# Routing scores: 32x32 Vector block transposes from PSUM in place of the TensorE transpose path, with related reordering on the Scalar, Vector and Tensor engines

A Trainium2 kernel in raw Bass, reviewed for correctness before it was run.

## The reference

~~~python
import numpy as np
import jax
import jax.numpy as jnp
def _softmax(x, axis=-1):
    return jax.nn.softmax(x, axis=axis)
def _gelu(x):
    return jax.nn.gelu(x, approximate=True)
def _silu(x):
    return jax.nn.silu(x)
def _sigmoid(x):
    return jax.nn.sigmoid(x)
def _layernorm(x, axis=-1, eps=1e-05):
    m = jnp.mean(x, axis=axis, keepdims=True)
    v = jnp.var(x, axis=axis, keepdims=True)
    return (x - m) / jnp.sqrt(v + eps)
def _scatter_add(tgt, idx, src, axis=0):
    return tgt.at[idx].add(src)
def _segment_sum(src, seg, n):
    return jax.ops.segment_sum(src, seg, n)
kernel_name = 'mk_adaln_ffn_d1_seqx_r4_4272a4'
def setup_inputs(seed: int=0):
    np.random.seed(seed)
    _w = jnp.asarray
    def _rec_inputs():
        import jax
        import jax.numpy as jnp
        _rk = jax.random.key(seed)
        x = -0.000125 + 0.9999 * jax.random.normal(jax.random.fold_in(_rk, 1), (128, 64, 1024), jnp.float32)
        _lenS = 64 - jax.random.randint(jax.random.fold_in(_rk, 7), (128,), 0, max(1, 64 // 4) + 1, jnp.int32)
        _lenS2 = 64 - jax.random.randint(jax.random.fold_in(_rk, 8), (128,), 0, max(1, 64 // 4) + 1, jnp.int32)
        cond_128 = 0.0061147 + 1.02565 * jax.random.normal(jax.random.fold_in(_rk, 11), (128, 128), jnp.float32)
        return (x, cond_128)
    x, cond_128 = _rec_inputs()
    def _L0_cond_setup():
        import jax, jax.numpy as jnp
        import numpy as np
        K = 8
        T = 1.0
        D_EMBD = 128
        IN_C = 64
        OUT_C = 64
        BS = 32
        H = 1024
        HID = 128
        key = jax.random.key(seed)
        ks = jax.random.split(key, 10)
        s = lambda fan_in: 1.0 / np.sqrt(fan_in)
        return {'x': jax.random.normal(ks[0], (BS, IN_C, H), dtype=jnp.float32), 'embedding': jax.random.normal(ks[1], (BS, D_EMBD), dtype=jnp.float32), 'W0': jax.random.normal(ks[2], (D_EMBD, HID), dtype=jnp.float32) * s(D_EMBD), 'b0': jnp.zeros((HID,), dtype=jnp.float32), 'W1': jax.random.normal(ks[3], (HID, HID), dtype=jnp.float32) * s(HID), 'b1': jnp.zeros((HID,), dtype=jnp.float32), 'W2': jax.random.normal(ks[4], (HID, K), dtype=jnp.float32) * s(HID), 'b2': jnp.zeros((K,), dtype=jnp.float32), 'weight': jax.random.normal(ks[5], (K, OUT_C, IN_C, 1), dtype=jnp.float32) * s(IN_C), 'bias_k': jax.random.normal(ks[6], (K, OUT_C), dtype=jnp.float32) * 0.1}
    _L0_cond_all = _L0_cond_setup()
    _L0_cond_in = {k: v for k, v in _L0_cond_all.items() if k in ('W0', 'b0', 'W1', 'b1', 'W2', 'b2', 'weight', 'bias_k')}
    del _L0_cond_all
    def _L0_ffn_setup():
        import jax, jax.numpy as jnp
        import numpy as np
        K_TOP = 8
        key = jax.random.key(seed)
        k1, k2, k3 = jax.random.split(key, 3)
        B, S, H, E = (4, 1024, 1024, 64)
        hidden_states = jax.random.normal(k1, (B, S, H), dtype=jnp.float32)
        router_weight = jax.random.normal(k2, (E, H), dtype=jnp.float32)
        router_bias = jnp.zeros((E,), dtype=jnp.float32)
        expert_bias = jax.random.normal(k3, (E, H), dtype=jnp.float32) * 0.1
        return {'hidden_states': hidden_states, 'router_weight': router_weight, 'router_bias': router_bias, 'expert_bias': expert_bias}
    _L0_ffn_all = _L0_ffn_setup()
    _L0_ffn_in = {k: v for k, v in _L0_ffn_all.items() if k in ('router_weight', 'router_bias', 'expert_bias')}
    del _L0_ffn_all
    return {'x': x, 'cond_128': cond_128, 'L0_cond_W0': _L0_cond_in['W0'], 'L0_cond_b0': _L0_cond_in['b0'], 'L0_cond_W1': _L0_cond_in['W1'], 'L0_cond_b1': _L0_cond_in['b1'], 'L0_cond_W2': _L0_cond_in['W2'], 'L0_cond_b2': _L0_cond_in['b2'], 'L0_cond_weight': _L0_cond_in['weight'], 'L0_cond_bias_k': _L0_cond_in['bias_k'], 'L0_ffn_router_weight': _L0_ffn_in['router_weight'], 'L0_ffn_router_bias': _L0_ffn_in['router_bias'], 'L0_ffn_expert_bias': _L0_ffn_in['expert_bias']}
def reference(x, cond_128, L0_cond_W0, L0_cond_b0, L0_cond_W1, L0_cond_b1, L0_cond_W2, L0_cond_b2, L0_cond_weight, L0_cond_bias_k, L0_ffn_router_weight, L0_ffn_router_bias, L0_ffn_expert_bias):
    import jax
    import jax.numpy as jnp
    def _L0_cond_ref(x, embedding, W0, b0, W1, b1, W2, b2, weight, bias_k):
        import jax, jax.numpy as jnp
        import numpy as np
        K = 8
        T = 1.0
        D_EMBD = 128
        IN_C = 64
        OUT_C = 64
        BS = 32
        H = 1024
        HID = 128
        h = jax.nn.gelu(embedding @ W0 + b0, approximate=False)
        h = jax.nn.gelu(h @ W1 + b1, approximate=False)
        att = jax.nn.softmax((h @ W2 + b2) / T, axis=-1)
        agg_w = jnp.einsum('bk,koi->boi', att, weight[..., 0])
        agg_b = att @ bias_k
        out = jnp.einsum('boi,bih->boh', agg_w, x) + agg_b[:, :, None]
        return out
    def _L0_ffn_ref(hidden_states, router_weight, router_bias, expert_bias):
        import jax, jax.numpy as jnp
        import numpy as np
        K_TOP = 8
        B, S, H = hidden_states.shape
        E = router_weight.shape[0]
        T = B * S
        flat = hidden_states.reshape(T, H)
        logits = jnp.einsum('th,eh->te', flat, router_weight) + router_bias
        scores = jax.nn.softmax(logits, axis=-1)
        topk_w, topk_idx = jax.lax.top_k(scores, K_TOP)
        w_sum = topk_w.sum(axis=-1, keepdims=True)
        w_dense = jnp.zeros((T, E), dtype=scores.dtype).at[jnp.arange(T)[:, None], topk_idx].add(topk_w)
        bias_mix = jnp.einsum('te,eh->th', w_dense, expert_bias)
        out = flat * w_sum + bias_mix
        return out.reshape(B, S, H)
    x = x + _L0_ffn_ref(_L0_cond_ref(x, cond_128, L0_cond_W0, L0_cond_b0, L0_cond_W1, L0_cond_b1, L0_cond_W2, L0_cond_b2, L0_cond_weight, L0_cond_bias_k), L0_ffn_router_weight, L0_ffn_router_bias, L0_ffn_expert_bias)
    return x
_drawn_inputs = setup_inputs
def setup_inputs(seed=0):
    import zlib
    import numpy as np
    out = dict(_drawn_inputs(seed))
    spreads = {'L0_cond_b0': (0.0, 0.524),
     'L0_cond_b1': (0.0, 0.291),
     'L0_cond_b2': (0.0, 0.278),
     'L0_ffn_router_bias': (0.0, 2.0)}
    factors = {}
    for name, (base, spread) in spreads.items():
        noise = np.random.default_rng([zlib.crc32(name.encode()), seed]).standard_normal(out[name].shape)
        drawn = base * np.exp(spread * noise) if base else spread * noise
        out[name] = jnp.asarray(drawn.astype(out[name].dtype))
    for name, factor in factors.items():
        out[name] = (out[name] * factor).astype(out[name].dtype)
    return out
~~~

## The kernel before

This version passed the check below.

~~~python
import concourse.bass as bass
from concourse import mybir
from contextlib import ExitStack
import itertools
FP32 = mybir.dt.float32
ALU = mybir.AluOpType
ACT = mybir.ActivationFunctionType
AX = mybir.AxisListType
P = 128
Q = 32
B, C, H = 128, 64, 1024
K = 8
NE = 64
TOP = 8
D = 128
PAIR = P // C
NJ = B // PAIR
GT = 4
NG = NJ // GT
TILE = P * H
HC = H // P
BANK = 512
HH = H // BANK
UNITS = GT * HH
CU = BANK // P
OS = 8
GS = C // OS
SLOTS = 2 * GT
STEADY = 4
AHEAD = 4
STEPS = 10
def adaln_ffn_kernel(nc, x, cond, w0, b0, w1, b1, w2, b2, weight, bias_k, router, router_bias, expert_bias, out):
    x_tiles = x.rearrange("b c h -> (b c) h").rearrange("(j p) h -> j p h", p=P)
    x_flat, out_flat = x.rearrange("b c h -> (b c h)"), out.rearrange("b c h -> (b c h)")
    w_koi = weight.rearrange("k o i u -> k o (i u)")
    def tile_at(flat, start):
        return flat[bass.ds(start, TILE)].rearrange("(p h) -> p h", p=P)
    ctx = ExitStack()
    with ctx:
        def sb(name, shape):
            return ctx.enter_context(nc.sbuf_tensor(name, shape, FP32))
        def bank(name):
            return ctx.enter_context(nc.psum_tensor(name, [P, BANK], FP32))
        def sem(name):
            return ctx.enter_context(nc.semaphore(name))
        x_sb = sb("x_sb", [P, SLOTS, H])
        xe_sb = sb("xe_sb", [P, GT, PAIR, H])
        xT_sb = sb("xT_sb", [P, HC, GT * P])
        out_sb = sb("out_sb", [P, GT, H])
        zT_sb = sb("zT_sb", [P, PAIR * P])
        z_sb = sb("z_sb", [P, GT + 1, NE])
        at_blocks = sb("at_blocks", [P, GT, P])
        logit_bias = sb("logit_bias", [P, GT, NE])
        logits = sb("logits", [P, GT, NE])
        shifted = sb("shifted", [P, GT, NE])
        expd = sb("expd", [P, GT, NE])
        rest = sb("rest", [P, GT, NE])
        kept = sb("kept", [P, GT, NE])
        row_max = sb("row_max", [P, GT])
        top8 = sb("top8", [P, GT, TOP])
        sums = sb("sums", [P, 2, GT])
        inv_sums = sb("inv_sums", [P, 2, GT])
        w_sum = sb("w_sum", [P, 2, GT])
        out_bias = sb("out_bias", [P, 2, GT])
        w_inv_top = sb("w_inv_top", [C, GT, PAIR])
        diagonals = sb("diagonals", [C, GT, PAIR, C])
        shares = sb("shares", [P, GT, NE])
        mixT_sb = sb("mixT_sb", [P, 2, GT, P])
        aT_all = sb("aT_all", [P, NJ, C])
        aT_top = sb("aT_top", [C, NJ, PAIR, C])
        ab_all = sb("ab_all", [P, NJ])
        rT_sb = sb("rT_sb", [P, HC, NE])
        r_sum = sb("r_sum", [P, NE])
        rb_sb = sb("rb_sb", [P, NE])
        ident = sb("ident", [P, P])
        ones = sb("ones", [P, P])
        act_warm = sb("act_warm", [P, 1])
        own_half = sb("own_half", [P, PAIR])
        own_slice = sb("own_slice", [P, OS])
        cond_sb = sb("cond_sb", [B, D])
        condT_sb = sb("condT_sb", [D, B])
        w0_sb, w1_sb, w2_sb = sb("w0_sb", [D, D]), sb("w1_sb", [D, D]), sb("w2_sb", [D, K])
        b0_sb, b1_sb, b2_sb = sb("b0_sb", [D, 1]), sb("b1_sb", [D, 1]), sb("b2_sb", [B, K])
        h1T_sb, h2T_sb = sb("h1T_sb", [D, B]), sb("h2T_sb", [D, B])
        att_logits, att_shifted, att_exp = sb("att_logits", [B, K]), sb("att_shifted", [B, K]), sb("att_exp", [B, K])
        att_max, att_total, att_inv = sb("att_max", [B, 1]), sb("att_total", [B, 1]), sb("att_inv", [B, 1])
        att_wide = sb("att_wide", [B, PAIR, K, OS])
        att_diag = sb("att_diag", [P, OS, NJ])
        router_sb = sb("router_sb", [NE, H])
        w_rows = sb("w_rows", [P, GS, PAIR, C])
        bias_rows = sb("bias_rows", [P, PAIR, C])
        xT_ps = [bank("xT_ps0"), bank("xT_ps1")]
        out_ps = [bank("out_ps0"), bank("out_ps1")]
        zT_ps, z_ps, logit_ps, net_ps = bank("zT_ps"), bank("z_ps"), bank("logit_ps"), bank("net_ps")
        condT_ps, h1_ps, h2_ps, att_ps = net_ps[:, 0:B], net_ps[:, B:2 * B], net_ps[:, 2 * B:3 * B], net_ps[:, 3 * B:3 * B + K]
        rT_ps, r_sum_ps = z_ps[:, 0:HC * NE], z_ps[:, 0:HC * NE]
        attT_ps, ab_ps = logit_ps[:, 0:B], logit_ps[:, B:B + NJ]
        net_loaded = [sem(f"net_loaded{layer}") for layer in range(3)]
        mats_loaded = sem("mats_loaded")
        router_loaded = sem("router_loaded")
        experts_loaded = sem("experts_loaded")
        x_loaded = [sem(f"x_loaded{s}") for s in range(SLOTS)]
        stored = [sem(f"stored{k}") for k in range(GT)]
        consts_set = sem("consts_set")
        zeros_set = sem("zeros_set")
        net_pe = sem("net_pe")
        net_act = sem("net_act")
        net_dve = sem("net_dve")
        rT_done, rT_kept = sem("rT_done"), sem("rT_kept")
        r_sum_done, r_sum_kept = sem("r_sum_done"), sem("r_sum_kept")
        dve_consts = sem("dve_consts")
        ab_done, ab_kept = sem("ab_done"), sem("ab_kept")
        aT_done = sem("aT_done")
        aT_kept_act, aT_kept_dve = sem("aT_kept_act"), sem("aT_kept_dve")
        aT_top_ready = sem("aT_top_ready")
        xT_done, xT_kept = sem("xT_done"), sem("xT_kept")
        zT_done, zT_kept = sem("zT_done"), sem("zT_kept")
        z_done, z_kept = sem("z_done"), sem("z_kept")
        logits_done = sem("logits_done")
        blocks_ready, logit_bias_ready = sem("blocks_ready"), sem("logit_bias_ready")
        shifted_ready, exp_ready = sem("shifted_ready"), sem("exp_ready")
        out_bias_ready = sem("out_bias_ready")
        w_inv_ready, diagonals_ready = sem("w_inv_ready"), sem("diagonals_ready")
        mixT_ready = sem("mixT_ready")
        chain = sem("chain")
        logit_bias_scaled = sem("logit_bias_scaled")
        xe_ready = sem("xe_ready")
        out_done = sem("out_done")
        out_kept = sem("out_kept")
        def iterations(eng, body, first=1, last=NG):
            for g in range(first, STEADY):
                body(g, g % 2)
            with eng.Fori(0, (last - STEADY) // 2) as n:
                for parity in range(2):
                    body(2 * n + (STEADY + parity), parity, n)
            for g in range(last, NG + 2):
                body(g, g % 2)
        def loads(g, parity, n, older=0):
            return (g - older) // 2 + 1 if n is None else n + STEADY // 2 + 1 - (older if parity == 0 else 0)
        def stages(g, n):
            return (True, True, True) if n is not None else (g < NG, 1 <= g <= NG, 2 <= g)
        def aT_slice(s):
            return aT_all[:].rearrange("p j (a s) -> p a j s", s=GS)[:, :, :, s]
        block = ctx.enter_context(nc.Block())
        @block.sync
        def _(sp):
            def load_x(s):
                sp.dma_start(x_sb[:, s, :], x_tiles[s]).then_inc(x_loaded[s], 16)
            sp.dma_start(cond_sb[:], cond).then_inc(net_loaded[0], 16)
            sp.dma_start(w0_sb[:], w0).then_inc(net_loaded[0], 16)
            sp.dma_start(b0_sb[:], b0.unsqueeze(1)).then_inc(net_loaded[0], 16)
            sp.dma_start(w1_sb[:], w1).then_inc(net_loaded[1], 16)
            sp.dma_start(b1_sb[:], b1.unsqueeze(1)).then_inc(net_loaded[1], 16)
            sp.dma_start(w2_sb[:], w2).then_inc(net_loaded[2], 16)
            sp.dma_start(b2_sb[:], b2.partition_broadcast(B)).then_inc(net_loaded[2], 16)
            load_x(0)
            sp.dma_start(router_sb[:], router).then_inc(router_loaded, 16)
            sp.dma_start(rb_sb[:], router_bias.partition_broadcast(P)).then_inc(router_loaded, 16)
            for s in range(1, SLOTS):
                load_x(s)
            for k in range(GT):
                for p in range(PAIR):
                    sp.dma_start(xe_sb[C:P, k, p, :], expert_bias).then_inc(experts_loaded, 16)
            def early(value):
                register = sp.alloc_register(f"early{next(names)}")
                sp.reg_mov(register, value)
                return sp.snap(register, min_val=0, max_val=UNITS * NG)
            names = itertools.count()
            def body(g, parity, n=None):
                transposing, _, putting_out = stages(g, n)
                load_at = [GT * TILE * (g + 1) + TILE * k for k in range(GT)]
                store_at = [GT * TILE * (g - 2) + TILE * k for k in range(GT)]
                slot_free = [GT * (g - 1) + k + 1 for k in range(GT)]
                kept = [UNITS * (g - 2) + HH * (k + 1) for k in range(GT)]
                if n is not None:
                    kept = [early(v) for v in kept]
                for k in range(GT):
                    if n is not None or (transposing and 1 <= g <= NG - 2):
                        s = (1 - parity) * GT + k
                        sp.wait_ge(xe_ready, slot_free[k])
                        if n is None and g == 1:
                            sp.wait_ge(xT_done, HH * (k + 1))
                        sp.dma_start(x_sb[:, s, :], tile_at(x_flat, load_at[k])).then_inc(x_loaded[s], 16)
                    if putting_out:
                        if n is None and g == NG + 1 and k == GT - 1:
                            halves = tile_at(out_flat, store_at[k]).rearrange("p (h n) -> h p n", h=HH)
                            for h in range(HH):
                                sp.wait_ge(out_kept, kept[k] - HH + h + 1)
                                sp.dma_start(halves[h], out_sb[:, k, BANK * h:BANK * h + BANK]).then_inc(stored[k], 16)
                            continue
                        sp.wait_ge(out_kept, kept[k])
                        sp.dma_start(tile_at(out_flat, store_at[k]), out_sb[:, k, :]).then_inc(stored[k], 16)
            iterations(sp, body, last=NG - 2)
            for k in range(GT):
                sp.wait_ge(stored[k], 16 * (NG + (HH - 1 if k == GT - 1 else 0)))
        @block.gpsimd
        def _(pool):
            pool.memset(ident[:], 0.0).then_inc(consts_set, 1)
            pool.wait_ge(consts_set, 1)
            pool.affine_select(out=ident[:], in_=ident[:], compare_op=ALU.not_equal, fill=1.0, base=0,
                               pattern=[[-1, P]], channel_multiplier=1).then_inc(consts_set, 1)
            pool.memset(ones[:], 1.0).then_inc(consts_set, 1)
            pool.wait_ge(zeros_set, 1)
            for p in range(PAIR):
                rows = slice(C * p, C * p + C)
                pool.dma_start(w_rows[rows, :, p, :], w_koi.rearrange("k (s g) i -> (k s) g i", g=GS)).then_inc(mats_loaded, 16)
                pool.dma_start(bias_rows[rows, p, :],
                               bias_k.unsqueeze(1).to_broadcast([K, OS, C])).then_inc(mats_loaded, 16)
            pool.wait_ge(r_sum_kept, 1)
            pool.wait_ge(router_loaded, 32)
            pool.wait_ge(ab_kept, 1)
            pool.wait_ge(aT_kept_act, GS // 2)
            pool.wait_ge(aT_kept_dve, GS // 2)
            pool.wait_ge(dve_consts, 2)
            def body(g, parity, n=None):
                _, routing, _ = stages(g, n)
                if not routing:
                    return
                q = g - 1
                if n is not None or q >= 1:
                    pool.wait_ge(logits_done, q)
                pool.tensor_tensor(at_blocks[:].rearrange("p k (a c) -> p k a c", a=PAIR),
                                   aT_all[:, bass.ds(GT * q, GT), :].unsqueeze(2).to_broadcast([P, GT, PAIR, C]),
                                   own_half[:].unsqueeze(1).unsqueeze(3).to_broadcast([P, GT, PAIR, C]),
                                   ALU.mult).then_inc(blocks_ready, 1)
                if n is not None or q >= 1:
                    pool.wait_ge(shifted_ready, q)
                pool.tensor_tensor(logit_bias[:], ab_all[:, bass.ds(GT * q, GT)].unsqueeze(2).to_broadcast([P, GT, NE]),
                                   r_sum[:].unsqueeze(1).to_broadcast([P, GT, NE]), ALU.mult).then_inc(logit_bias_scaled, 1)
                pool.wait_ge(logit_bias_scaled, q + 1)
                pool.tensor_tensor(logit_bias[:], logit_bias[:], rb_sb[:].unsqueeze(1).to_broadcast([P, GT, NE]),
                                   ALU.add).then_inc(logit_bias_ready, 1)
                pool.wait_ge(w_inv_ready, q + 1)
                if n is not None or q >= 1:
                    pool.wait_ge(mixT_ready, q)
                pool.tensor_tensor(diagonals[:].rearrange("i k a o -> i (k a) o"),
                                   ident[0:C, 0:C].unsqueeze(1).to_broadcast([C, GT * PAIR, C]),
                                   w_inv_top[:].rearrange("i k a -> i (k a)").unsqueeze(2).to_broadcast([C, GT * PAIR, C]),
                                   ALU.mult).then_inc(diagonals_ready, 1)
            iterations(pool, body)
        @block.scalar
        def _(act):
            def keep_xT(g, u):
                act.wait_ge(xT_done, UNITS * g + u + 1)
                k, h = u // HH, u % HH
                nc.scalar.activation(xT_sb[:, CU * h:CU * h + CU, P * k:P * k + P],
                                     xT_ps[h][:].rearrange("p (c t) -> p c t", c=CU), ACT.Copy).then_inc(xT_kept, 1)
            def keep_out(g, parity, u, n):
                q, k, h = g - 2, u // HH, u % HH
                if h == 0 and (n is not None or q >= 1):
                    act.wait_ge(stored[k], 16 * q)
                if u == 0:
                    act.wait_ge(out_bias_ready, q + 1)
                act.wait_ge(out_done, UNITS * q + u + 1)
                nc.scalar.activation(out_sb[:, k, BANK * h:BANK * h + BANK], out_ps[h][:], ACT.Identity,
                                     bias=out_bias[:, parity, k:k + 1], scale=w_sum[:, parity, k:k + 1]).then_inc(out_kept, 1)
            def keep_z(g):
                act.wait_ge(z_done, g)
                nc.scalar.activation(z_sb[:, 0:GT, :], z_ps[:, 0:GT * NE].rearrange("p (m e) -> p m e", m=GT),
                                     ACT.Copy).then_inc(z_kept, 1)
            def keep_zT(g):
                act.wait_ge(zT_done, g)
                nc.scalar.activation(zT_sb[:], zT_ps[:, 0:PAIR * P], ACT.Copy).then_inc(zT_kept, 1)
            def exponentials(g):
                act.wait_ge(shifted_ready, g)
                nc.scalar.activation(expd[:], shifted[:], ACT.Exp).then_inc(exp_ready, 1)
            def body(g, parity, n=None):
                transposing, routing, putting_out = stages(g, n)
                ahead = AHEAD if n is None and g == 2 else 0
                if routing and not ahead:
                    keep_zT(g)
                for u in range(UNITS + 1):
                    if transposing and ahead <= u < UNITS:
                        keep_xT(g, u)
                    if routing and u == 1:
                        keep_z(g)
                    if putting_out and u >= 1:
                        keep_out(g, parity, u - 1, n)
                    if routing and u == 2:
                        exponentials(g)
            act.wait_ge(consts_set, 3)
            nc.scalar.activation(act_warm[:], ones[:, 0:1], ACT.Gelu)
            act.wait_ge(net_pe, 1)
            nc.scalar.activation(condT_sb[:], condT_ps, ACT.Copy).then_inc(net_act, 1)
            act.wait_ge(net_loaded[0], 48)
            act.wait_ge(net_pe, 2)
            nc.scalar.activation(h1T_sb[:], h1_ps, ACT.Gelu, bias=b0_sb[:, 0:1]).then_inc(net_act, 1)
            act.wait_ge(net_loaded[1], 32)
            act.wait_ge(net_pe, 3)
            nc.scalar.activation(h2T_sb[:], h2_ps, ACT.Gelu, bias=b1_sb[:, 0:1]).then_inc(net_act, 1)
            nc.scalar.activation(act_warm[:], ones[:, 0:1], ACT.Exp)
            act.wait_ge(net_dve, 3)
            nc.scalar.activation(att_exp[:], att_shifted[:], ACT.Exp).then_inc(net_act, 1)
            for u in range(0, 2 * HH):
                keep_xT(0, u)
            for s in range(GS):
                if s % 2 == 0:
                    act.wait_ge(aT_done, s + 1)
                    nc.scalar.activation(aT_slice(s), out_ps[0][:].rearrange("p (a j) -> p a j", a=OS),
                                         ACT.Copy).then_inc(aT_kept_act, 1)
                if s + 2 * HH < UNITS:
                    keep_xT(0, s + 2 * HH)
            keep_zT(1)
            for u in range(UNITS):
                keep_xT(1, u)
                if u == 1:
                    keep_z(1)
                if u == 5:
                    exponentials(1)
            keep_zT(2)
            for u in range(AHEAD):
                keep_xT(2, u)
            iterations(act, body, first=2)
        @block.vector
        def _(dve):
            def copy_x(q, parity, k, x_loads):
                s = parity * GT + k
                dve.wait_ge(x_loaded[s], 16 * x_loads)
                if type(q) is not int or q >= 1:
                    dve.wait_ge(out_done, UNITS * (q - 1) + HH * (k + 1))
                for p in range(PAIR):
                    last = nc.vector.tensor_copy(xe_sb[0:C, k, p, :], x_sb[C * p:C * p + C, s, :])
                last.then_inc(xe_ready, 1)
            for p in range(PAIR):
                rows = slice(C * p, C * p + C)
                nc.vector.memset(bias_rows[rows, 1 - p, :], 0.0)
                last = nc.vector.memset(w_rows[rows, :, 1 - p, :], 0.0)
            last.then_inc(zeros_set, 1)
            nc.vector.memset(z_sb[:, GT, :], 0.0).then_inc(zeros_set, 1)
            dve.wait_ge(consts_set, 2)
            nc.vector.tensor_reduce(own_slice[:], ident[:].rearrange("p (q s) -> p s q", s=OS), AX.X, ALU.add).then_inc(dve_consts, 1)
            nc.vector.tensor_reduce(own_half[:], ident[:].rearrange("p (a c) -> p a c", a=PAIR), AX.X, ALU.add).then_inc(dve_consts, 1)
            dve.wait_ge(net_loaded[2], 32)
            dve.wait_ge(net_pe, 4)
            nc.vector.tensor_tensor(att_logits[:], att_ps, b2_sb[:], ALU.add).then_inc(net_dve, 1)
            dve.wait_ge(net_dve, 1)
            nc.vector.tensor_reduce(att_max[:], att_logits[:], AX.X, ALU.max).then_inc(net_dve, 1)
            dve.wait_ge(net_dve, 2)
            nc.vector.tensor_scalar(att_shifted[:], att_logits[:], att_max[:, 0:1], None, ALU.subtract).then_inc(net_dve, 1)
            dve.wait_ge(net_act, 4)
            nc.vector.tensor_reduce(att_total[:], att_exp[:], AX.X, ALU.add).then_inc(net_dve, 1)
            dve.wait_ge(net_dve, 4)
            nc.vector.reciprocal(att_inv[:], att_total[:]).then_inc(net_dve, 1)
            dve.wait_ge(net_dve, 5)
            nc.vector.tensor_scalar(att_wide[:].rearrange("b p k s -> b p (k s)").rearrange("b p (k s) -> b p k s", k=K),
                                    att_exp[:].unsqueeze(1).unsqueeze(3).to_broadcast([B, PAIR, K, OS]),
                                    att_inv[:, 0:1], None, ALU.mult).then_inc(net_dve, 1)
            dve.wait_ge(dve_consts, 1)
            dve.wait_ge(net_pe, 5)
            for p in range(PAIR):
                rows = slice(C * p, C * p + C)
                mine = attT_ps[rows].rearrange("r (j p) -> r p j", p=PAIR)[:, p, :]
                nc.vector.tensor_tensor(att_diag[rows], mine.unsqueeze(1).to_broadcast([C, OS, NJ]),
                                        own_slice[rows].unsqueeze(2).to_broadcast([C, OS, NJ]), ALU.mult).then_inc(net_dve, 1)
            dve.wait_ge(rT_done, 1)
            nc.vector.tensor_copy(rT_sb[:], rT_ps.rearrange("p (c e) -> p c e", c=HC)).then_inc(rT_kept, 1)
            dve.wait_ge(ab_done, 1)
            nc.vector.tensor_copy(ab_all[:], ab_ps).then_inc(ab_kept, 1)
            for s in range(1, GS, 2):
                dve.wait_ge(aT_done, s + 1)
                nc.vector.tensor_copy(aT_slice(s), out_ps[1][:].rearrange("p (a j) -> p a j", a=OS)).then_inc(aT_kept_dve, 1)
                copy_x(0, 0, s // 2, 1)
            dve.wait_ge(r_sum_done, 1)
            nc.vector.tensor_reduce(r_sum[:], r_sum_ps.rearrange("p (c e) -> p e c", c=HC), AX.X, ALU.add).then_inc(r_sum_kept, 1)
            dve.wait_ge(aT_kept_act, GS // 2)
            dve.wait_ge(aT_kept_dve, GS // 2)
            for p in range(PAIR):
                nc.vector.tensor_copy(aT_top[:, :, p, :], aT_all[C * p:C * p + C]).then_inc(aT_top_ready, 1)
            dve.wait_ge(aT_top_ready, PAIR)
            dve.wait_ge(ab_kept, 1)
            def body(g, parity, n=None):
                transposing, routing, putting_out = stages(g, n)
                if not routing:
                    return
                q, q_parity, q_loads = g - 1, 1 - parity, loads(g, parity, n, older=1)
                def step(m):
                    dve.wait_ge(chain, STEPS * q + m)
                dve.wait_ge(logit_bias_ready, q + 1)
                dve.wait_ge(logits_done, q + 1)
                nc.vector.tensor_tensor(logits[:], logit_ps[:].rearrange("p (k n) -> p k n", k=GT)[:, :, 0:NE],
                                        logit_bias[:], ALU.add).then_inc(chain, 1)
                step(1)
                nc.vector.tensor_reduce(row_max[:], logits[:], AX.X, ALU.max).then_inc(chain, 1)
                step(2)
                nc.vector.tensor_tensor(shifted[:], logits[:], row_max[:].unsqueeze(2).to_broadcast([P, GT, NE]),
                                        ALU.subtract).then_inc(shifted_ready, 1)
                if putting_out:
                    copy_x(q, q_parity, 0, q_loads)
                dve.wait_ge(exp_ready, q + 1)
                nc.vector.tensor_reduce(sums[:, 0, :], expd[:], AX.X, ALU.add).then_inc(chain, 1)
                for k in range(GT):
                    last = nc.vector.max(top8[:, k, :], expd[:, k, :])
                last.then_inc(chain, 1)
                step(4)
                nc.vector.tensor_reduce(sums[:, 1, :], top8[:], AX.X, ALU.add).then_inc(chain, 1)
                for k in range(GT):
                    last = nc.vector.match_replace(rest[:, k, :], top8[:, k, :], expd[:, k, :], 0.0)
                last.then_inc(chain, 1)
                step(5)
                nc.vector.reciprocal(inv_sums[:], sums[:]).then_inc(chain, 1)
                step(6)
                nc.vector.tensor_tensor(kept[:], expd[:], rest[:], ALU.subtract).then_inc(chain, 1)
                step(7)
                for p in range(PAIR):
                    rows = slice(C * p, C * p + C)
                    last = nc.vector.tensor_tensor(w_inv_top[:, :, p], sums[rows, 0, :], inv_sums[rows, 1, :], ALU.mult)
                last.then_inc(w_inv_ready, 1)
                nc.vector.tensor_tensor(w_sum[:, q_parity, :], sums[:, 1, :], inv_sums[:, 0, :], ALU.mult).then_inc(chain, 1)
                step(8)
                nc.vector.tensor_tensor(shares[:], kept[:], inv_sums[:, 1, :].unsqueeze(2).to_broadcast([P, GT, NE]),
                                        ALU.mult).then_inc(chain, 1)
                step(9)
                nc.vector.tensor_tensor(out_bias[:, q_parity, :], w_sum[:, q_parity, :], ab_all[:, bass.ds(GT * q, GT)],
                                        ALU.mult).then_inc(out_bias_ready, 1)
                early = range(1, GT - 1) if transposing and putting_out else range(0)
                late = range(GT - 1 if transposing else 1, GT) if putting_out else range(0)
                for k in early:
                    copy_x(q, q_parity, k, q_loads)
                step(10)
                for row in range(0, P, Q):
                    for col in range(0, NE, Q):
                        nc.vector.transpose(mixT_sb[C + col:C + col + Q, q_parity, :, row:row + Q],
                                            shares[row:row + Q, :, col:col + Q])
                dve.wait_ge(diagonals_ready, q + 1)
                nc.vector.tensor_tensor(mixT_sb[0:C, q_parity].rearrange("i k r -> i (k r)"),
                                        aT_top[:, bass.ds(GT * q, GT), :, :].rearrange("i k a o -> i (k a o)"),
                                        diagonals[:].rearrange("i k a o -> i (k a o)"), ALU.add).then_inc(mixT_ready, 1)
                for k in late:
                    copy_x(q, q_parity, k, q_loads)
            iterations(dve, body)
        @block.tensor
        def _(pe):
            def transpose_x(g, parity, u, x_loads, n=None):
                k, h = u // HH, u % HH
                if h == 0:
                    pe.wait_ge(x_loaded[parity * GT + k], 16 * x_loads)
                if n is not None or UNITS * g + u >= HH:
                    pe.wait_ge(xT_kept, UNITS * g + u - HH + 1)
                for c in range(CU):
                    last = nc.tensor.transpose(xT_ps[h][:, P * c:P * c + P],
                                               x_sb[:, parity * GT + k, P * (CU * h + c):P * (CU * h + c + 1)], ident[:])
                last.then_inc(xT_done, 1)
            def make_zT(g):
                pe.wait_ge(xT_kept, UNITS * g + UNITS)
                for c in range(HC):
                    for s in range(2):
                        last = nc.tensor.matmul(zT_ps[NE * s:NE * s + NE, 0:PAIR * P], rT_sb[:, c, :],
                                                xT_sb[:, c, PAIR * P * s:PAIR * P * (s + 1)], start=(c == 0), stop=(c == HC - 1))
                last.then_inc(zT_done, 1)
            def make_z(g):
                pe.wait_ge(zT_kept, g)
                for m in range(2):
                    last = nc.tensor.transpose(z_ps[:, P * m:P * m + P], zT_sb[:, P * m:P * m + P], ident[:])
                last.then_inc(z_done, 1)
            def make_logits(g):
                pe.wait_ge(blocks_ready, g)
                pe.wait_ge(z_kept, g)
                for k in range(GT):
                    m = 2 * (k % 2) + k // 2
                    last = nc.tensor.matmul(logit_ps[:, P * k:P * k + P], at_blocks[:, k, :],
                                            z_sb[:, m:m + 2, :].rearrange("p m e -> p (m e)"), start=True, stop=True)
                last.then_inc(logits_done, 1)
            def make_out(g, parity, u, n):
                q, k, h = g - 2, u // HH, u % HH
                if u == 0:
                    pe.wait_ge(mixT_ready, q + 1)
                if h == 0:
                    pe.wait_ge(xe_ready, GT * q + k + 1)
                if n is not None or UNITS * q + u >= HH:
                    pe.wait_ge(out_kept, UNITS * q + u - HH + 1)
                for p in range(PAIR):
                    last = nc.tensor.matmul(out_ps[h][C * p:C * p + C, :], mixT_sb[:, parity, k, C * p:C * p + C],
                                            xe_sb[:, k, p, BANK * h:BANK * h + BANK], start=True, stop=True)
                last.then_inc(out_done, 1)
            def body(g, parity, n=None):
                transposing, routing, putting_out = stages(g, n)
                x_loads = loads(g, parity, n)
                ahead = AHEAD if n is None and g == 2 else 0
                for u in range(UNITS + 1):
                    if transposing and ahead <= u < UNITS:
                        transpose_x(g, parity, u, x_loads, n)
                    if routing and u == 1:
                        make_z(g)
                    if routing and u == 2:
                        make_logits(g)
                    if putting_out and u >= 1:
                        make_out(g, parity, u - 1, n)
                if transposing:
                    make_zT(g)
            pe.wait_ge(consts_set, 2)
            pe.wait_ge(net_loaded[0], 48)
            nc.tensor.transpose(condT_ps, cond_sb[:], ident[:]).then_inc(net_pe, 1)
            pe.wait_ge(net_act, 1)
            nc.tensor.matmul(h1_ps, w0_sb[:], condT_sb[:], start=True, stop=True).then_inc(net_pe, 1)
            pe.wait_ge(net_loaded[1], 32)
            pe.wait_ge(net_act, 2)
            nc.tensor.matmul(h2_ps, w1_sb[:], h1T_sb[:], start=True, stop=True).then_inc(net_pe, 1)
            pe.wait_ge(net_loaded[2], 32)
            pe.wait_ge(net_act, 3)
            nc.tensor.matmul(att_ps, h2T_sb[:], w2_sb[:], start=True, stop=True).then_inc(net_pe, 1)
            for u in range(0, HH):
                transpose_x(0, 0, u, 1)
            pe.wait_ge(net_dve, 6)
            nc.tensor.transpose(attT_ps, att_wide[:].rearrange("b p k s -> b (p k s)"), ident[:]).then_inc(net_pe, 1)
            pe.wait_ge(router_loaded, 32)
            for c in range(HC):
                last = nc.tensor.transpose(rT_ps[:, NE * c:NE * c + NE], router_sb[:, P * c:P * c + P], ident[0:NE, 0:NE])
            last.then_inc(rT_done, 1)
            for u in range(HH, 2 * HH):
                transpose_x(0, 0, u, 1)
            pe.wait_ge(net_dve, 8)
            pe.wait_ge(mats_loaded, 16 * 2 * PAIR)
            nc.tensor.matmul(ab_ps, bias_rows[:].rearrange("p a o -> p (a o)"), att_diag[:, 0, :], start=True, stop=True).then_inc(ab_done, 1)
            for s in range(GS):
                if s >= 2:
                    pe.wait_ge((aT_kept_act, aT_kept_dve)[s % 2], s // 2)
                nc.tensor.matmul(out_ps[s % 2][:], w_rows[:, s, :, :].rearrange("p a i -> p (a i)"),
                                 att_diag[:].rearrange("p a j -> p (a j)"), start=True, stop=True).then_inc(aT_done, 1)
                if s + 2 * HH < UNITS:
                    transpose_x(0, 0, s + 2 * HH, 1)
            pe.wait_ge(rT_kept, 1)
            pe.wait_ge(consts_set, 3)
            nc.tensor.matmul(r_sum_ps, ones[:], rT_sb[:].rearrange("p c e -> p (c e)"), start=True, stop=True).then_inc(r_sum_done, 1)
            make_zT(0)
            pe.wait_ge(r_sum_kept, 1)
            pe.wait_ge(aT_kept_act, GS // 2)
            pe.wait_ge(aT_kept_dve, GS // 2)
            pe.wait_ge(zeros_set, 2)
            for u in range(UNITS):
                transpose_x(1, 1, u, 1)
                if u == 1:
                    make_z(1)
                if u == 3:
                    make_logits(1)
            make_zT(1)
            for u in range(AHEAD):
                transpose_x(2, 0, u, 2)
            pe.wait_ge(experts_loaded, 16 * GT * PAIR)
            iterations(pe, body, first=2)
_INS = ['x', 'cond_128', 'L0_cond_W0', 'L0_cond_b0', 'L0_cond_W1', 'L0_cond_b1', 'L0_cond_W2', 'L0_cond_b2',
        'L0_cond_weight', 'L0_cond_bias_k', 'L0_ffn_router_weight', 'L0_ffn_router_bias', 'L0_ffn_expert_bias']
_OUTS = [((B, C, H), 'float32')]
def kernel(**inputs):
    import numpy as _np
    import concourse.bacc as _bacc
    from concourse import mybir as _mybir
    from concourse.bass_utils import run_bass_kernel_spmd as _run
    nc = _bacc.Bacc("TRN2", target_bir_lowering=False, num_devices=1)
    arrays, args = {}, []
    for name in _INS:
        a = _np.ascontiguousarray(inputs[name])
        arrays[f"in_{name}_dram"] = a
        args.append(nc.dram_tensor(f"in_{name}_dram", a.shape, _mybir.dt.from_np(a.dtype), kind="ExternalInput").ap())
    for i, (shape, dtype) in enumerate(_OUTS):
        dt = _mybir.dt.from_np(_np.dtype(dtype))
        args.append(nc.dram_tensor(f"out_{i}_dram", shape, dt, kind="ExternalOutput").ap())
    adaln_ffn_kernel(nc, *args)
    r = _run(nc, [arrays], core_ids=[0])
    got = tuple(r.results[0][f"out_{i}_dram"] for i in range(len(_OUTS)))
    return got[0]
~~~

## The change

The change shortens the path from the router product to the logits. The Vector engine transposes `zT_ps` in 32x32 blocks straight into `z_sb`, replacing a Scalar copy, two TensorE transposes and a second Scalar copy. `z_sb` now holds the tiles in natural order, so the logit matmuls index it by `k`. The logits and exponentials move a little later in each trip to give the Vector engine time, and Scalar takes over half of the one-off `aT_top` copy.

~~~diff
--- before.py
+++ after.py
@@ -46,9 +46,8 @@
         x_sb = sb("x_sb", [P, SLOTS, H])
         xe_sb = sb("xe_sb", [P, GT, PAIR, H])
         xT_sb = sb("xT_sb", [P, HC, GT * P])
         out_sb = sb("out_sb", [P, GT, H])
-        zT_sb = sb("zT_sb", [P, PAIR * P])
         z_sb = sb("z_sb", [P, GT + 1, NE])
         at_blocks = sb("at_blocks", [P, GT, P])
         logit_bias = sb("logit_bias", [P, GT, NE])
         logits = sb("logits", [P, GT, NE])
@@ -90,11 +89,11 @@
         w_rows = sb("w_rows", [P, GS, PAIR, C])
         bias_rows = sb("bias_rows", [P, PAIR, C])
         xT_ps = [bank("xT_ps0"), bank("xT_ps1")]
         out_ps = [bank("out_ps0"), bank("out_ps1")]
-        zT_ps, z_ps, logit_ps, net_ps = bank("zT_ps"), bank("z_ps"), bank("logit_ps"), bank("net_ps")
+        zT_ps, r_ps, logit_ps, net_ps = bank("zT_ps"), bank("r_ps"), bank("logit_ps"), bank("net_ps")
         condT_ps, h1_ps, h2_ps, att_ps = net_ps[:, 0:B], net_ps[:, B:2 * B], net_ps[:, 2 * B:3 * B], net_ps[:, 3 * B:3 * B + K]
-        rT_ps, r_sum_ps = z_ps[:, 0:HC * NE], z_ps[:, 0:HC * NE]
+        rT_ps, r_sum_ps = r_ps[:, 0:HC * NE], r_ps[:, 0:HC * NE]
         attT_ps, ab_ps = logit_ps[:, 0:B], logit_ps[:, B:B + NJ]
         net_loaded = [sem(f"net_loaded{layer}") for layer in range(3)]
         mats_loaded = sem("mats_loaded")
         router_loaded = sem("router_loaded")
@@ -113,10 +112,9 @@
         aT_done = sem("aT_done")
         aT_kept_act, aT_kept_dve = sem("aT_kept_act"), sem("aT_kept_dve")
         aT_top_ready = sem("aT_top_ready")
         xT_done, xT_kept = sem("xT_done"), sem("xT_kept")
-        zT_done, zT_kept = sem("zT_done"), sem("zT_kept")
-        z_done, z_kept = sem("z_done"), sem("z_kept")
+        zT_done, z_ready = sem("zT_done"), sem("z_ready")
         logits_done = sem("logits_done")
         blocks_ready, logit_bias_ready = sem("blocks_ready"), sem("logit_bias_ready")
         shifted_ready, exp_ready = sem("shifted_ready"), sem("exp_ready")
         out_bias_ready = sem("out_bias_ready")
@@ -240,8 +238,10 @@
             iterations(pool, body)
         @block.scalar
         def _(act):
             def keep_xT(g, u):
+                if u == 0 and (type(g) is not int or g >= 1):
+                    act.wait_ge(zT_done, g)
                 act.wait_ge(xT_done, UNITS * g + u + 1)
                 k, h = u // HH, u % HH
                 nc.scalar.activation(xT_sb[:, CU * h:CU * h + CU, P * k:P * k + P],
                                      xT_ps[h][:].rearrange("p (c t) -> p c t", c=CU), ACT.Copy).then_inc(xT_kept, 1)
@@ -253,31 +253,20 @@
                     act.wait_ge(out_bias_ready, q + 1)
                 act.wait_ge(out_done, UNITS * q + u + 1)
                 nc.scalar.activation(out_sb[:, k, BANK * h:BANK * h + BANK], out_ps[h][:], ACT.Identity,
                                      bias=out_bias[:, parity, k:k + 1], scale=w_sum[:, parity, k:k + 1]).then_inc(out_kept, 1)
-            def keep_z(g):
-                act.wait_ge(z_done, g)
-                nc.scalar.activation(z_sb[:, 0:GT, :], z_ps[:, 0:GT * NE].rearrange("p (m e) -> p m e", m=GT),
-                                     ACT.Copy).then_inc(z_kept, 1)
-            def keep_zT(g):
-                act.wait_ge(zT_done, g)
-                nc.scalar.activation(zT_sb[:], zT_ps[:, 0:PAIR * P], ACT.Copy).then_inc(zT_kept, 1)
             def exponentials(g):
                 act.wait_ge(shifted_ready, g)
                 nc.scalar.activation(expd[:], shifted[:], ACT.Exp).then_inc(exp_ready, 1)
             def body(g, parity, n=None):
                 transposing, routing, putting_out = stages(g, n)
                 ahead = AHEAD if n is None and g == 2 else 0
-                if routing and not ahead:
-                    keep_zT(g)
                 for u in range(UNITS + 1):
                     if transposing and ahead <= u < UNITS:
                         keep_xT(g, u)
-                    if routing and u == 1:
-                        keep_z(g)
                     if putting_out and u >= 1:
                         keep_out(g, parity, u - 1, n)
-                    if routing and u == 2:
+                    if routing and u == 3:
                         exponentials(g)
             act.wait_ge(consts_set, 3)
             nc.scalar.activation(act_warm[:], ones[:, 0:1], ACT.Gelu)
             act.wait_ge(net_pe, 1)
@@ -299,16 +288,15 @@
                     nc.scalar.activation(aT_slice(s), out_ps[0][:].rearrange("p (a j) -> p a j", a=OS),
                                          ACT.Copy).then_inc(aT_kept_act, 1)
                 if s + 2 * HH < UNITS:
                     keep_xT(0, s + 2 * HH)
-            keep_zT(1)
+            act.wait_ge(aT_kept_act, GS // 2)
+            act.wait_ge(aT_kept_dve, GS // 2)
+            nc.scalar.activation(aT_top[:, :, 1, :], aT_all[C:P], ACT.Copy).then_inc(aT_top_ready, 1)
             for u in range(UNITS):
                 keep_xT(1, u)
-                if u == 1:
-                    keep_z(1)
                 if u == 5:
                     exponentials(1)
-            keep_zT(2)
             for u in range(AHEAD):
                 keep_xT(2, u)
             iterations(act, body, first=2)
         @block.vector
@@ -363,10 +351,9 @@
             dve.wait_ge(r_sum_done, 1)
             nc.vector.tensor_reduce(r_sum[:], r_sum_ps.rearrange("p (c e) -> p e c", c=HC), AX.X, ALU.add).then_inc(r_sum_kept, 1)
             dve.wait_ge(aT_kept_act, GS // 2)
             dve.wait_ge(aT_kept_dve, GS // 2)
-            for p in range(PAIR):
-                nc.vector.tensor_copy(aT_top[:, :, p, :], aT_all[C * p:C * p + C]).then_inc(aT_top_ready, 1)
+            nc.vector.tensor_copy(aT_top[:, :, 0, :], aT_all[0:C]).then_inc(aT_top_ready, 1)
             dve.wait_ge(aT_top_ready, PAIR)
             dve.wait_ge(ab_kept, 1)
             def body(g, parity, n=None):
                 transposing, routing, putting_out = stages(g, n)
@@ -374,8 +361,16 @@
                     return
                 q, q_parity, q_loads = g - 1, 1 - parity, loads(g, parity, n, older=1)
                 def step(m):
                     dve.wait_ge(chain, STEPS * q + m)
+                dve.wait_ge(zT_done, q + 1)
+                for s in range(2):
+                    for col in range(0, NE, Q):
+                        for row in range(0, P, Q):
+                            last = nc.vector.transpose(z_sb[row:row + Q, 2 * s:2 * s + 2, col:col + Q],
+                                                       zT_ps[NE * s + col:NE * s + col + Q, 0:2 * P].rearrange(
+                                                           "e (k r) -> e k r", k=2)[:, :, row:row + Q])
+                last.then_inc(z_ready, 1)
                 dve.wait_ge(logit_bias_ready, q + 1)
                 dve.wait_ge(logits_done, q + 1)
                 nc.vector.tensor_tensor(logits[:], logit_ps[:].rearrange("p (k n) -> p k n", k=GT)[:, :, 0:NE],
                                         logit_bias[:], ALU.add).then_inc(chain, 1)
@@ -446,20 +441,14 @@
                     for s in range(2):
                         last = nc.tensor.matmul(zT_ps[NE * s:NE * s + NE, 0:PAIR * P], rT_sb[:, c, :],
                                                 xT_sb[:, c, PAIR * P * s:PAIR * P * (s + 1)], start=(c == 0), stop=(c == HC - 1))
                 last.then_inc(zT_done, 1)
-            def make_z(g):
-                pe.wait_ge(zT_kept, g)
-                for m in range(2):
-                    last = nc.tensor.transpose(z_ps[:, P * m:P * m + P], zT_sb[:, P * m:P * m + P], ident[:])
-                last.then_inc(z_done, 1)
             def make_logits(g):
                 pe.wait_ge(blocks_ready, g)
-                pe.wait_ge(z_kept, g)
+                pe.wait_ge(z_ready, g)
                 for k in range(GT):
-                    m = 2 * (k % 2) + k // 2
                     last = nc.tensor.matmul(logit_ps[:, P * k:P * k + P], at_blocks[:, k, :],
-                                            z_sb[:, m:m + 2, :].rearrange("p m e -> p (m e)"), start=True, stop=True)
+                                            z_sb[:, k:k + 2, :].rearrange("p k e -> p (k e)"), start=True, stop=True)
                 last.then_inc(logits_done, 1)
             def make_out(g, parity, u, n):
                 q, k, h = g - 2, u // HH, u % HH
                 if u == 0:
@@ -478,11 +467,9 @@
                 ahead = AHEAD if n is None and g == 2 else 0
                 for u in range(UNITS + 1):
                     if transposing and ahead <= u < UNITS:
                         transpose_x(g, parity, u, x_loads, n)
-                    if routing and u == 1:
-                        make_z(g)
-                    if routing and u == 2:
+                    if routing and u == 3:
                         make_logits(g)
                     if putting_out and u >= 1:
                         make_out(g, parity, u - 1, n)
                 if transposing:
@@ -527,11 +514,9 @@
             pe.wait_ge(aT_kept_dve, GS // 2)
             pe.wait_ge(zeros_set, 2)
             for u in range(UNITS):
                 transpose_x(1, 1, u, 1)
-                if u == 1:
-                    make_z(1)
-                if u == 3:
+                if u == 4:
                     make_logits(1)
             make_zT(1)
             for u in range(AHEAD):
                 transpose_x(2, 0, u, 2)
~~~

## The check

The check is the build for the chip, then a run in the instruction-level simulator with its race detector on. The run must end, and the outputs must be finite and agree with the reference within bounds. The ways it can end:

A. it passes
B. a data race: two accesses to the same memory (SBUF, PSUM or DRAM) that nothing orders, a PSUM bank conflict among them
C. a semaphore race: a wait that different increments can meet, or an increment or clear that is not ordered with a wait and can change what the wait sees
D. deadlock or hang: instructions wait on each other for ever, whether the build finds the cycle, the simulator stops, or the run times out
E. NaN or inf turns up in an output or on the way
F. wrong values: finite, but they differ from the reference by more than the check allows
G. a read of memory that was never written or still holds another tile's data, or an access out of bounds
H. the build refuses the kernel: no space, an operand or instruction that the hardware rules do not allow, or a check of the builder such as low-precision accumulation
I. the chip stops the program with an error

## The review, before the run

**Orderings that used to run through Scalar.** The removed `keep_zT` and `keep_z` also ordered other buffers, so each needs a new edge.

- `xT_sb`: Scalar overwrites what `make_zT(g-1)` reads. `keep_xT` now does `act.wait_ge(zT_done, g)` at `u == 0`, and `make_zT(g-1)` raises `zT_done` to g. Group 2 runs units 0..3 in the prologue, so its `u == 0` wait happens there. In the loop `g` is not an int, so the wait is emitted. Safe.
- `zT_ps`: Vector reads it after `dve.wait_ge(zT_done, q + 1)`. The next writer, `make_zT(g)`, follows `make_logits(g)` in PE order, which waits `z_ready >= g`. That increment sits on the last of 16 transposes. The bank has no other user. Safe.
- `z_sb`: Vector's write for q follows `logits_done >= q`, waited in the previous trip. `zT_done >= q+1` also implies it, because PE runs `make_logits(q)` before `make_zT(q)`. Safe.
- `logit_ps`: PE must not overwrite it before Vector has read the previous logits. Vector raises `z_ready` g after the whole trip g-1, including `step(1)`. Safe.
- `w_sum` and `out_bias`: Vector trip g rewrites the parity that Scalar read in trip g-1. Vector first waits `exp_ready >= g`, and `exponentials(g)` follows every `keep_out` of trip g-1. Safe.
- `mixT_sb`: PE reads it in trip g+1 and Vector rewrites it in g+2, after `zT_done >= g+2`. Safe.
- `x_sb`: a reload waits `xe_ready`, and steady `copy_x` follows `logits_done`, hence all transposes of that group. Trip 1 keeps its explicit `xT_done` wait.

**Counts.** `z_ready` rises once per routing trip, 16 in all; PE waits for 1..16. `zT_done` also reaches 16. `chain` still rises ten times per trip, matching `STEPS`.

**Layout.** `zT_ps[64s+e, 128j+r]` holds tile `2s+j`. The output slice `2*s:2*s+2` puts it in slot `2s+j = k`, which matches `z_sb[:, k:k+2, :]`. The blocks cover 2 halves x 2 columns x 4 rows x 2 tiles, so slots 0..3 are fully written. For k=3 the extra slot 4 is the zeroed one, guarded by `zeros_set` 2. Only columns 0:NE of each product are used.

**Operands.** The shapes are `[32, 2, 32]` on both sides, the same form as the existing `mixT_sb` transposes, with start partitions 0/32/64/96. The new element is a PSUM source. The Trainium skill's PSUM page lets VectorE read any dtype at element alignment, and one PSUM input is within the limit. fp32 moves exactly.

**Prologue.** `aT_top_ready` now gets one increment from Scalar and one from Vector. The only wait is for 2, the total, so both are required. Scalar waits for both `aT_kept` counts at 4 before reading `aT_all[C:P]`. Vector raises its four without needing that later Scalar work, so there is no cycle. The shapes are `[64, 64, 64]` on both sides.

**Deadlock walk, trip g.**
- PE at u=3 waits for `z_ready` g. That needs Vector trip g-1, whose last `copy_x` needs outputs from PE trip g-1.
- Vector then needs logits, with `make_out` units 0 and 1 already issued for `copy_x` k=0.
- Scalar reaches `exponentials(g)` after `keep_out` unit 2. PE issues that unit right after the logits, and it needs `mixT_ready` and `xe_ready` from Vector trip g-1.
- In the prologue, logits come at u=4 and need `keep_xT(1,2)`. Scalar blocks on `shifted_ready` only after unit 5.
- In trip 2, units 0..3 are already transposed and the order still works. Trip 16 has no transposes, and `exponentials` still runs.

**Build.** `z_ps` becomes `r_ps`, so eight banks remain. No reference to `zT_sb`, `z_done`, `z_kept` or `zT_kept` survives.

Least trust: the Vector transpose reading PSUM, then the semaphore shared by two engines. Nothing shown rules out either.

A 87%, B 4%, C 2%, D 2%, E 0.5%, F 1.5%, G 0.5%, H 2%, I 0.5%

Forecast: A

## The result

The version passed the check.

## Why

The run confirms that the version passes. The explanation below comes from the code. No earlier try and no run with a part left out is shown, so every slip named here is not run.

**`z_sb` and `zT_ps`.** Vector reads the bank after `dve.wait_ge(zT_done, q + 1)`. PE reads `z_sb` after `pe.wait_ge(z_ready, g)`, and that increment sits on the last of the 16 transposes. From group 1 on, PE reaches `make_zT(g)` only after `make_logits(g)`, so the same wait keeps the bank unwritten while Vector reads it. Without the `z_ready` wait, PE could read half-written scores. `zT_ps` has a second guard: `make_zT(g)` waits for the last `xT_kept` of group g, whose copy stands behind `exponentials(g)`, which waits for Vector's `shifted` of the same trip.

The other direction also holds. Vector rewrites `z_sb` for q only after it waited for `logits_done` q in the trip before.

**Tile order.** The two old TensorE transposes left tile 2s+j in slot 2j+s, so `m = 2 * (k % 2) + k // 2` undid the swap. The new writes go to `z_sb[row:row + Q, 2 * s:2 * s + 2, col:col + Q]`, which puts tile 2s+j in slot 2s+j. `z_sb[:, k:k + 2, :]` is therefore the right slice. Keeping the old `m` would have sent k=1 to tile 2 and k=2 to tile 1, giving finite but wrong logits.

**`xT_sb`.** `keep_zT` used to stand between `make_zT(g-1)` and the next group's copies. `act.wait_ge(zT_done, g)` at `u == 0` now does so, in the prologue for groups 1 and 2 as well. PE order gives a second argument. `make_zT(g-1)` precedes every `transpose_x(g, ...)`, whose `xT_done` Scalar also awaits. The run does not show whether the explicit wait is strictly needed.

**`aT_top_ready`.** One increment now comes from Scalar and one from Vector. `dve.wait_ge(aT_top_ready, PAIR)` asks for 2, the whole total, so neither increment alone can meet it. A wait for 1 could have been met by either. Scalar also waits for `aT_kept_act` and `aT_kept_dve` at 4. Without the second, its read of slices 5 and 7 would be unordered; slices 1 and 3 are already ordered through PE's own `aT_kept_dve` waits and the `aT_done` that Scalar awaits at `s == 6`.

**Progress in a steady trip.** On PE, `transpose_x(g, u)` needs `keep_xT(g, u-2)`. On Scalar, `exponentials(g)` stands after `keep_xT(g, 3)` and `keep_out` unit 2. PE puts the logits at `u == 3`, after a transpose that needs only `keep_xT(g, 1)`, so they are issued while Scalar can still serve PE.

Had the logits been at `u == 6`, `transpose_x(g, 6)` would wait for `keep_xT(g, 4)`. That copy stands behind `exponentials(g)` in Scalar's order, which needs those logits: a deadlock.

**Later reuse.** With NG = 16, `z_ready` and `zT_done` both rise to 16. Vector rewrites a parity of `w_sum` and `out_bias` only after `exp_ready` g, which follows every `keep_out` of Scalar's trip g-1.

The evidence does not settle the speed of the new path or the margin to the error bound.

## On a chip

The pass does not show how a chip handles an fp32 32x32 Vector transpose with its source in PSUM: the Trainium skill's page "VectorE: DVE Perf Modes" describes the 32x32 blocks with an SBUF destination and says nothing of a PSUM source. The skill's page "PSUM — Partial Sum Buffer" allows VectorE reads of PSUM in general and says overlapping accesses by two engines to one bank and quadrant raise an error; the waits in the code keep PE and Vector apart on `zT_ps`.

## The review in hindsight

The forecast was right. What decided it was listing each ordering that the removed Scalar copies had carried and finding a line that carries it now, together with the slot arithmetic "slot `2s+j = k`".

One statement is too strong: "each needs a new edge". For `xT_sb`, PE order already puts `make_zT(g-1)` before the transposes whose `xT_done` Scalar awaits, so the new wait may be a second guard. The review used this kind of PE-order argument for `z_sb` but not here. The conclusion is unaffected.

The deadlock walk showed that the chosen positions work but did not compute how much room they have. Counting the two-unit lead of PE over `keep_xT` gives it: by the waits in the code, and not run, the steady logits could sit as late as `u == 5`.

## What to carry to other kernels

When a copy between engines is removed, list every buffer whose reuse its waits also ordered, and find the line that orders each one now. When a semaphore gains a second incrementing engine, check that no wait on it can be met by different increments, for example because it asks for the full total. When a layout changes, derive the slot index again on both the writing and the reading side. When a step moves within a software pipeline, count how far one engine can run ahead before it needs work that stands behind the moved wait.
